# A change to a kernel

A Trainium2 kernel in Tile for eight cores. Each change is traced through the code before it is run; then its result is given, and at the end why.

## The inputs

From the reference program:

~~~python
kernel_name = 'mk_adaln_attn_ffn_d1_seqx_r4_66250a'
~~~

The reference program's inputs, by name, type and shape, before any split over the cores:

~~~text
x: bfloat16 [32, 256, 256]
cond_8: bfloat16 [32, 8]
L0_cond_W_base: bfloat16 [256, 256]
L0_cond_b_base: bfloat16 [256]
L0_cond_As: bfloat16 [8, 16, 256]
L0_cond_Bs: bfloat16 [8, 256, 16]
L0_attn_Wq: bfloat16 [256, 256]
L0_attn_Wk: bfloat16 [256, 256]
L0_attn_Wv: bfloat16 [256, 256]
L0_attn_Wb: bfloat16 [16, 256]
L0_attn_Wo: bfloat16 [256, 256]
L0_attn_conv_q: bfloat16 [256, 4]
L0_attn_conv_k: bfloat16 [256, 4]
L0_attn_conv_v: bfloat16 [256, 4]
L0_attn_o_norm_w: bfloat16 [16]
L0_cond2_weight: bfloat16 [8, 256, 256]
L0_cond2_mask: bfloat16 [256, 256]
L0_cond2_bias: bfloat16 [256]
L0_ffn_W_fc: bfloat16 [1024, 256]
L0_ffn_W_proj: bfloat16 [256, 1024]
~~~

## The kernel

This version passes the check below. Parts that the changes do not touch are left out, as marked.

~~~python
import numpy as np
import concourse.bass as bass
import concourse.tile as tile
from concourse import mybir
from concourse.replica_groups import PhysicalAddress, get_dma_mask_from_physical, logical_to_physical_core_id
F32 = mybir.dt.float32
BF = mybir.dt.bfloat16
ACT = mybir.ActivationFunctionType
ALU = mybir.AluOpType
AX = mybir.AxisListType
def input_shard_spec():
    ax = ("core_a", "core_b", "hbm")
    return {"x": (ax, None, None), "cond_8": (ax, None)}
def _lif_count(y):
    mem, n = 0.0, 0
    for _ in range(5):
# ... lines 17 to 19 left out
def _lif_thresholds():
    res = []
    for c in range(1, 6):
        lo, hi = 0.0, 4.0
        for _ in range(80):
            mid = 0.5 * (lo + hi)
            if _lif_count(mid) >= c:
                hi = mid
            else:
# ... lines 29 to 34 stand in the diff
    ones = (p[:, None] // 16 == p[None, :] // 16).astype(np.float64)
    ist = (p[:, None] % 16 == np.arange(16)[None, :]).astype(np.float64)
    tri = (np.arange(16)[None, :] >= p[:, None] % 16).astype(np.float64)
# ... lines 38 to 45 stand in the diff
    src = arm.pa
    dst_phys = logical_to_physical_core_id(base % 128, arm.node_id_4, trn_type="TRN2")
    dst = PhysicalAddress.from_phys(dst_phys, node_id=arm.node_id_4)
    return dst.pnc, dst.rid, get_dma_mask_from_physical(src.phys, dst_phys)
def _route_from(arm, base, r):
    a = logical_to_physical_core_id(base % 128 + r, arm.node_id_4, trn_type="TRN2")
    b = logical_to_physical_core_id(base % 128, arm.node_id_4, trn_type="TRN2")
    return get_dma_mask_from_physical(a, b)
def kernel(tc, ins, outs):
    nc = tc.nc
    NG, NB = 2, 2
    NN = 2 * NB
    out = outs[0]
    V, S, P, T, D = nc.vector, nc.scalar, nc.gpsimd, nc.tensor, nc.sync
    table = nc.inline_tensor(_const_table(), name="consts_tbl")
    from contextlib import ExitStack
# ... lines 62 to 79 stand in the diff
        D.dma_start(xn[:, 0:4, :], xsrc[:, 0:4, :])
        early0 = cp.tile([128, 8192], BF, name="early0", tag="exB1")
        early1 = cp.tile([128, 8192], BF, name="early1", tag="exC1")
        offs = [0, 0]
        def carve(which, n):
            o = offs[which]
            offs[which] += n
# ... lines 87 to 95 left out
        S.dma_start(as_n, ins["L0_cond_As"][:, :, :].flatten_outer_dims())
# ... lines 97 to 123 left out
        wfc_n = ld_rows("L0_ffn_W_fc", D, 1024)
        wpj_n = ld_rows("L0_ffn_W_proj", D, 256)
        def zeroed(tag):
            t = cp.tile([128, 64, 128], BF, name="ex" + tag, tag="ex" + tag)
            P.memset(t[:].rearrange("p a b -> p (a b)").bitcast(F32), 0.0)
            return t
        exA0 = zeroed("A0")
        with nc.allow_non_contiguous_dma("small parameter loads"):
            P.dma_start(y_bc[:], ins["cond_8"][:, :].flatten().unsqueeze(0).to_broadcast([128, 32]))
            P.dma_start(bias2[:], ins["L0_cond2_bias"][:].rearrange("(n p) -> p n", p=128))
            P.dma_start(onw[:], ins["L0_attn_o_norm_w"][:].unsqueeze(1))
        kqis = []
        for gi in range(NG):
            t = gp.tile([128, 3, 2, NB, 256], BF, name="kqi", tag=f"kqi{gi}")
            P.tensor_copy(t[:, 1].rearrange("p n b (i s) -> p (n b i) s", s=16), ist.unsqueeze(1).to_broadcast([128, 64, 16]))
            kqis.append(t)
        exA = [exA0, zeroed("A1")]
# ... lines 141 to 152 stand in the diff
        V.tensor_copy(bb32, bbase[:])
        def transposes(dst_view, blocks, scale=None, act=False):
            for i0 in range(0, len(blocks), 8):
                bl = blocks[i0:i0 + 8]
                pt = ps.tile([128, 8, 128], BF, name="tp", tag="mm")
                for j, a in enumerate(bl):
                    T.transpose(pt[:, j, :], a, ident)
                if act and scale is None:
                    S.copy(dst_view(i0, i0 + len(bl)), pt[:, 0:len(bl), :])
                elif scale is None:
                    V.tensor_copy(dst_view(i0, i0 + len(bl)), pt[:, 0:len(bl), :])
                else:
                    V.tensor_scalar(dst_view(i0, i0 + len(bl)), pt[:, 0:len(bl), :], scale, None, op0=ALU.mult)
        xT = cp.tile([128, 2, 4, 256], BF, name="xT")
        def do_xT(gi):
            for ct in range(2):
                pt = ps.tile([128, 4, 128], BF, name="tp", tag="mm")
                for j in range(4):
                    T.transpose(pt[:, j, :], xn[:, gi * 4 + j, ct * 128:(ct + 1) * 128], ident)
                V.tensor_copy(xT[:, ct, gi * 2:gi * 2 + 2, :].rearrange("p b l -> p (b l)"), pt[:].rearrange("p a b -> p (a b)"))
        def wT(name, nat, nrow, ncol, scale=None, act=False):
            t = cp.tile([128, ncol // 128, nrow], BF, name=name)
            R, C = nrow // 128, ncol // 128
            flat = t[:].rearrange("p c (r q) -> p (c r) q", q=128)
            transposes(lambda a, b: flat[:, a:b, :], [nat[:, r, c * 128:(c + 1) * 128] for c in range(C) for r in range(R)], scale, act)
            return t
        do_xT(0)
        asT = wT("asT", as_n.unsqueeze(1), 128, 256)
        wbT = wT("wbT", wb_n, 256, 256)
        bsT = wT("bsT", bs_n.rearrange("p n e r -> p n (e r)"), 256, 128)
        wtap = {}
        def make_tap(j, nat):
            dg = gp.tile([128, 2, 4, 128], BF, name=f"dg{j}", tag=f"s{(9, 12, 9)[j]}{(0, 0, 1)[j]}")
            V.tensor_tensor(dg[:].rearrange("p a k o -> p (a k) o"),
                            cv[:, j].rearrange("p a k -> p (a k)").unsqueeze(2).to_broadcast([128, 8, 128]),
                            ident.unsqueeze(1).to_broadcast([128, 8, 128]), op=ALU.mult)
            t = cp.tile([128, 2, 4, 256], BF, name=f"wtap{j}", tag=f"wtap{j}")
            for ot in range(2):
                for ct in range(2):
                    pb = bank()
                    T.matmul(pb[:], nat[:, ot, ct * 128:(ct + 1) * 128], dg[:, ot].rearrange("p k o -> p (k o)"), start=True, stop=True)
                    if ct:
                        S.copy(t[:, ct, :, ot * 128:(ot + 1) * 128], pb[:].rearrange("p (k o) -> p k o", k=4))
                    else:
                        V.tensor_copy(t[:, ct, :, ot * 128:(ot + 1) * 128], pb[:].rearrange("p (k o) -> p k o", k=4))
            wtap[j] = t
        make_tap(1, wk_n)
        wbetaT = cp.tile([128, 2, 16], BF, name="wbetaT")
        pt = ps.tile([128, 2, 16], BF, name="tp", tag="mm")
        for ct in range(2):
            T.transpose(pt[:, ct, :], wbeta_n[:, ct * 128:(ct + 1) * 128], cst[0:16, 0:16])
        V.tensor_copy(wbetaT[:], pt[:])
        w = {}
        def late_weights():
            V.tensor_copy(b232, bias2[:])
            po_ = bank("po_")
            T.matmul(po_[:, 0:1], rep16, onw[:], start=True, stop=True)
            V.tensor_copy(onw32, po_[:, 0:1])
            dy = carve(1, 4096).rearrange("p (g b o) -> p g b o", g=8, b=4)
            yv = y_bc[:].rearrange("p (b g) -> p b g", g=8)
            for g in range(8):
                P.tensor_tensor(dy[:, g], yv[:, :, g].unsqueeze(2).to_broadcast([128, 4, 128]),
                                ident.unsqueeze(1).to_broadcast([128, 4, 128]), op=ALU.mult)
            w["maskT"] = wT("maskT", mask_n, 256, 256, act=True)
            yield
            w["wfcT"] = wT("wfcT", wfc_n, 1024, 256, act=True)
            yield
            w["wpjT"] = wT("wpjT", wpj_n, 256, 1024, act=True)
            yield
            wbot = cp.tile([128, 2, 4, 256], BF, name="wbot")
            w["wbot"] = wbot
            for tt in range(2):
                for ot in range(2):
                    pb = bank()
                    for g in range(8):
                        T.matmul(pb[:], w2_n[:, g, ot, tt * 128:(tt + 1) * 128], dy[:, g].rearrange("p b o -> p (b o)"), start=(g == 0), stop=(g == 7))
                    wr = gp.tile([128, 512], F32, name="wr", tag="ln", bufs=2)
                    S.copy(wr[:], pb[:])
                    P.tensor_tensor(wbot[:, tt, :, ot * 128:(ot + 1) * 128], wr[:].rearrange("p (b o) -> p b o", b=4),
# ... lines 232 to 237 stand in the diff
            b0 = gi * NB
            pm = bank()
            for ct in range(2):
                T.matmul(pm[:], asT[:, ct, :], xT[:, ct, b0:b0 + NB, :].rearrange("p b l -> p (b l)"), start=(ct == 0), stop=(ct == 1))
            ms = gp.tile([128, NB, 256], BF, name="ms", tag=f"s11{gi}")
            for b in range(NB):
                S.activation(ms[:, b, :], pm[:, b * 256:(b + 1) * 256], ACT.Copy, scale=cond2x[:, b0 + b:b0 + b + 1])
            hT = gp.tile([128, 2, NB, 259], BF, name="hT", tag=f"s3{gi}")
            V.memset(hT[:, :, :, 0:3], 0.0)
            for ot in range(2):
                ph = bank()
                for ct in range(2):
                    T.matmul(ph[:], wbT[:, ct, ot * 128:(ot + 1) * 128], xT[:, ct, b0:b0 + NB, :].rearrange("p b l -> p (b l)"), start=(ct == 0), stop=False)
                T.matmul(ph[:], bsT[:, 0, ot * 128:(ot + 1) * 128], ms[:].rearrange("p b l -> p (b l)"), start=False, stop=True)
                V.tensor_scalar(hT[:, ot, :, 3:259], ph[:].rearrange("p (b l) -> p b l", b=NB), bb32[:, ot:ot + 1], None, op0=ALU.add)
# ... lines 253 to 294 stand in the diff
            n = 0
            for ct in range(2):
                for k in range(4):
                    T.matmul(pc[:], wtap[j][:, ct, k, ht * 128:(ht + 1) * 128], g["hT"][:, ct, :, k:k + 256], start=(n == 0), stop=(n == 7))
                    n += 1
            S.activation(dst, pc[:].rearrange("p (b l) -> p b l", b=NB), ACT.Silu)
        def stage_vv(gi):
            g = st[gi]
            vT = gp.tile([128, 2, NB, 256], BF, name="vT", tag=f"s3v{gi}" if False else f"s4{gi}")
            for ht in range(2):
                conv(g, 2, ht, vT[:, ht])
            P.tensor_tensor(vT[:].rearrange("p n b l -> p (n b l)"), vT[:].rearrange("p n b l -> p (n b l)"), g["rb"][:].rearrange("p n b l -> p (n b l)"), op=ALU.mult)
            g["vT"] = vT
        def stage_qq(gi):
            g = st[gi]
# ... lines 310 to 322 stand in the diff
            for h in range(8):
                sl = slice(16 * h, 16 * h + 16)
                D.dma_start(dst[sl, g0:g1, sl], sv[sl, g0:g1])
        def expand_v(dst, src, g0, g1):
            n = g1 - g0
            V.tensor_tensor(dst[:, g0:g1, :].rearrange("p g (h x) -> p g h x", x=16),
                            src.rearrange("p (g x) -> p g x", x=16)[:, g0:g1].unsqueeze(2).to_broadcast([128, n, 8, 16]),
                            ones16.rearrange("p (h x) -> p h x", x=16).unsqueeze(1).to_broadcast([128, n, 8, 16]), op=ALU.mult)
        def kf(gi, a):
            return st[gi]["kqi"][:, a].rearrange("p n b l -> p (n b l)")
        def stage_e1(gi):
            g = st[gi]
            expand(exA[gi], kf(gi, 0))
        def stage_g(gi):
            g = st[gi]
            A = exA[gi]
            kall = g["kqi"][:].rearrange("p a n b l -> p a (n b l)")
            gc = gp.tile([128, 16, NN, 16], BF, name="gc", tag=f"s1{gi}")
            kc = gp.tile([128, 16, NN, 16], BF, name="kc", tag=f"s2{gi}")
            for i4 in range(4):
                pg = bank()
                for i in range(4):
                    for n in range(NN):
                        grp = n * 16 + i4 * 4 + i
                        o0 = (i * NN + n) * 32
                        T.matmul(pg[:, o0:o0 + 32], A[:, grp, :], kall[:, 0:2, grp * 16:grp * 16 + 16], start=True, stop=True)
                pf = pg[:].rearrange("p (g a t) -> p g a t", a=2, t=16)
                sl = slice(i4 * 4, i4 * 4 + 4)
                if gi == 0:
                    V.tensor_scalar(gc[:, sl].rearrange("p i n t -> p (i n) t"), pf[:, :, 0, :], -1.0, None, op0=ALU.mult)
                else:
                    S.mul(gc[:, sl].rearrange("p i n t -> p (i n) t"), pf[:, :, 0, :], -1.0)
                S.copy(kc[:, sl].rearrange("p i n t -> p (i n) t"), pf[:, :, 1, :])
            g["kc"] = kc
            gii = gp.tile([128, 16, NN, 16], BF, name="gii", tag=f"s7{gi}")
            dg_ = dp.tile([8, 16, 16, 64], BF, name="dg_", tag="dg_")
            D.dma_start(dg_[:].rearrange("h s i x -> (h s) (i x)"), gc[:].rearrange("p i n t -> p (i n t)"))
            for h in range(8):
                D.dma_start(gii[16 * h:16 * h + 16].rearrange("i s n t -> i s (n t)"), dg_[h].rearrange("s i x -> i s x"))
            g["gii"] = gii
        def stage_qk(gi):
            g = st[gi]
            A = exA[gi]
            qf = kf(gi, 2)
            qc = gp.tile([128, 16, NN, 16], BF, name="qc", tag=f"s5{gi}")
            for half in range(2):
                pg = bank()
                for q in range(32):
                    grp = (q % NN) * 16 + half * 8 + q // NN
                    T.matmul(pg[:, q * 16:q * 16 + 16], A[:, grp, :], qf[:, grp * 16:grp * 16 + 16], start=True, stop=True)
                V.tensor_tensor(qc[:, half * 8:half * 8 + 8].rearrange("p i n t -> p (i n) t"), pg[:].rearrange("p (g t) -> p g t", t=16), tri.unsqueeze(1).to_broadcast([128, 32, 16]), op=ALU.mult)
            g["qc"] = qc
        def stage_e2(gi):
            g = st[gi]
            if exps[gi] is None:
                exps[gi] = [zeroed("B1"), zeroed("C1")]
            B, C = exps[gi]
            expand(B, g["vT"][:].rearrange("p n b l -> p (n b l)"))
        def stage_e3(gi):
            expand(exps[gi][1], st[gi]["kc"][:].rearrange("p i n t -> p (i n t)"))
        def stage_v(gi):
            g = st[gi]
            B, C = exps[gi]
            vc = gp.tile([128, 16, NN, 16], BF, name="vc", tag=f"s3{gi}")
            for half in range(2):
                pv_ = bank()
                for q in range(32):
                    i, n = half * 8 + q // NN, q % NN
# ... lines 391 to 397 stand in the diff
            P.tensor_copy(tt[:], eye16.unsqueeze(2).to_broadcast([128, 16, NN, 16]))
            for t in range(1, 16):
                pr = gp.tile([128, 15 * NN * 15], BF, name="pr", tag="pr")
                pv = pr[:, 0:t * NN * t].rearrange("p (j n s) -> p j n s", j=t, n=NN)
                V.tensor_tensor(pv, an[:, t, :, 0:t].unsqueeze(1).to_broadcast([128, t, NN, t]), tt[:, 0:t, :, 0:t], op=ALU.mult)
# ... lines 403 to 408 stand in the diff
                D.dma_start(dt_[h].rearrange("s i x -> i s x"), tt[16 * h:16 * h + 16].rearrange("i s n t -> i s (n t)"))
            D.dma_start(tcp[:].rearrange("p i n t -> p (i n t)"), dt_[:].rearrange("h s i x -> (h s) (i x)"))
            B = exps[gi][0]
            for h in range(8):
                sl = slice(16 * h, 16 * h + 16)
                D.dma_start(B[sl, :, sl], dt_[h].rearrange("s i (n t) -> s (i n) t", t=16))
            g["tcp"] = tcp
        def stage_w(gi):
            g = st[gi]
            B, C = exps[gi]
            tcp, vc = g["tcp"], g["vc"]
            wc = gp.tile([128, 16, NN, 16], BF, name="wc", tag=f"s1{gi}")
            for half in range(2):
                pw = bank()
                for q in range(32):
                    i, n = half * 8 + q // NN, q % NN
                    T.matmul(pw[:, q * 16:q * 16 + 16], C[:, i * NN + n, :], tcp[:, i, n, :], start=True, stop=True)
                if gi == 0:
                    S.mul(wc[:, half * 8:half * 8 + 8].rearrange("p i n t -> p (i n t)"), pw[:], -1.0)
                else:
                    V.tensor_scalar(wc[:, half * 8:half * 8 + 8].rearrange("p i n t -> p (i n t)"), pw[:], -1.0, None, op0=ALU.mult)
            expand(exA[gi], wc[:].rearrange("p i n t -> p (i n t)"))
            yield
            u0 = gp.tile([128, 16, NN, 16], BF, name="u0", tag=f"s12{gi}")
            for half in range(2):
                pw = bank()
                for q in range(32):
                    i, n = half * 8 + q // NN, q % NN
                    T.matmul(pw[:, q * 16:q * 16 + 16], B[:, i * NN + n, :], vc[:, i, n, :], start=True, stop=True)
                if gi == 0:
                    S.copy(u0[:, half * 8:half * 8 + 8].rearrange("p i n t -> p (i n t)"), pw[:])
                else:
                    V.tensor_copy(u0[:, half * 8:half * 8 + 8].rearrange("p i n t -> p (i n t)"), pw[:])
            g["u0"] = u0
        def stage_scan(gi):
            g = st[gi]
            A = exA[gi]
            B, C = exps[gi]
            cut = CUT * NN
            u0 = g["u0"]
            uc = gp.tile([128, 16, NN, 16], BF, name="uc", tag=f"s7{gi}")
# ... lines 450 to 467 stand in the diff
                    ui = u0[:, 0]
                if i < 15:
# ... lines 470 to 478 stand in the diff
                    expand(C, uc[:].rearrange("p i n t -> p (i n t)"), 0, cut)
        def stage_tail(gi):
            g = st[gi]
            B, C = exps[gi]
            expand_v(B, g["sc"][:].rearrange("p i n t -> p (i n t)"), CUT * NN, 64)
            expand_v(C, g["uc"][:].rearrange("p i n t -> p (i n t)"), CUT * NN, 64)
        def stage_out(gi, w):
            g = st[gi]
            A, E = exps[gi]
# ... lines 488 to 494 stand in the diff
                    n = ht * NB + b
                    for i in range(16):
                        o0 = b * 256 + i * 16
# ... lines 498 to 523 stand in the diff
            for ct in range(2):
                px = bank()
                for ht in range(2):
# ... lines 527 to 541 stand in the diff
            for ot in range(2):
                ph = bank()
                for b in range(NB):
                    for tt in range(2):
                        T.matmul(ph[:, b * 256:(b + 1) * 256], wbot[:, tt, b0 + b, ot * 128:(ot + 1) * 128], x2T[:, tt, b, :], start=(tt == 0), stop=(tt == 1))
                S.activation(h2[:, ot].rearrange("p b l -> p (b l)"), ph[:], ACT.Identity, bias=b232[:, ot:ot + 1])
                yield
            hfa = [cp.tile([128, 4, 512], BF, name="hf", tag=f"wtap{q}") for q in range(2)]
            hf = lambda f: hfa[f // 4][:, f % 4, :]
            for f in range(8):
                pf = bank()
                for ct in range(2):
                    T.matmul(pf[:], w["wfcT"][:, ct, f * 128:(f + 1) * 128], h2[:, ct].rearrange("p b l -> p (b l)"), start=(ct == 0), stop=(ct == 1))
                r = gp.tile([128, 512], BF, name="r", tag="sq", bufs=2)
                S.activation(r[:], pf[:], ACT.Relu)
# ... lines 557 to 563 stand in the diff
                    j = j2 * 2 + jj
# ... lines 565 to 595 stand in the diff
                pass
        def weave(main, side, n):
# ... lines 598 to 654 stand in the diff
~~~

## The check

Each version is built for the chip and then run in the instruction-level simulator with its race detector on. The run must end, and the outputs must be finite and agree with the reference within bounds. A version can fail by a data race, a semaphore race, a deadlock, NaN or inf, wrong values, a read of memory that it has not written, or a refusal by the build. The simulator fills memory that was never written with NaN and refuses most reads of bytes that still belong to an earlier tile. Tile gives a tile its slot at its first write; tiles of one tag take their slots in the order in which the code first writes them, while other ready work may be reordered; a deadlock over slots is found when the kernel is built.

## Change 1, to the kernel above

~~~diff
--- before.py
+++ after.py
@@ -29,6 +29,10 @@
                 lo = mid
         res.append(hi)
     return res
+def _sign_bias(th):
+    t = np.float32(th)
+    up = t if t > th else np.nextafter(t, np.float32(np.inf))
+    return -float(np.float32(2.0) * up - np.spacing(t))
 def _const_table():
     p = np.arange(128)
     ident = np.eye(128)
@@ -38,8 +42,9 @@
     eye16 = np.broadcast_to(np.eye(16).reshape(1, 256), (128, 256))
     sel = (np.arange(128)[None, :] // 16 == p[:, None]).astype(np.float64)
     sel16 = (np.arange(256)[None, :] // 16 == p[:, None]).astype(np.float64)
+    ind = np.concatenate([(p[:, None] // 16 + 8 * j == np.arange(16)[None, :]) for j in range(2)], axis=1).astype(np.float64)
     rep = (np.arange(128)[None, :] % 16 == p[:, None]).astype(np.float64)
-    return np.concatenate([ident, ones, ist, tri, eye16, sel, rep, sel16], axis=1).astype(np.float32)
+    return np.concatenate([ident, ones, ist, tri, eye16, sel, rep, sel16, ind, 5.0 * ident, 0.5 * ident], axis=1).astype(np.float32)
 NARM = 512
 CUT = 10
 def _route(arm, base):
@@ -62,18 +67,18 @@
     with ExitStack() as es:
         cp = es.enter_context(tc.sbuf_pool(name="cp", bufs=1))
         gp = es.enter_context(tc.sbuf_pool(name="gp", bufs=1))
-        ps = es.enter_context(tc.psum_pool(name="ps", bufs=4))
-        pu = es.enter_context(tc.psum_pool(name="pu", bufs=2))
-        pst = es.enter_context(tc.psum_pool(name="pst", bufs=1))
+        ps = es.enter_context(tc.psum_pool(name="ps", bufs=8))
         dp = es.enter_context(tc.tile_pool(name="dp", bufs=2, space=bass.MemorySpace.DRAM if hasattr(bass, "MemorySpace") else bass.MemoryType.DRAM))
         def bank(name="mm", dt=F32, w=512):
             return ps.tile([128, w], dt, name=name, tag="mm")
-        cst = cp.tile([128, 1056], BF, name="cst")
+        cst = cp.tile([128, 1344], BF, name="cst")
         P.dma_start(cst[:], table[:, :])
         ident, ones16 = cst[:, 0:128], cst[:, 128:256]
         ist, tri = cst[:, 256:272], cst[:, 272:288]
         sel8, rep16 = cst[0:8, 544:672], cst[0:16, 672:800]
         sel16 = cst[0:16, 800:1056]
+        ind = cst[:, 1056:1088].rearrange("p (a h) -> p a h", a=2)
+        ident5, identh = cst[:, 1088:1216], cst[:, 1216:1344]
         eye16 = cst[:, 288:544].rearrange("p (j t) -> p j t", j=16)
         xn = cp.tile([128, 8, 256], BF, name="xn")
         xsrc = ins["x"][:, :, :].rearrange("b (l p) c -> p (b l) c", p=128)
@@ -141,12 +146,13 @@
         exps = [[zeroed("B0"), zeroed("C0")], None]
         small = cp.tile([128, 16], F32, name="small")
         cond2x, bb32, b232, onw32 = small[:, 0:4], small[:, 4:6], small[:, 6:8], small[:, 8:9]
-        tiny = small[:, 9:10]
-        half_, nfloor, floor_ = small[:, 10:11], small[:, 11:12], small[:, 12:13]
-        V.memset(tiny, 1e-18)
+        half_, p2 = small[:, 9:10], small[:, 10:11]
+        thb = small[:, 11:16]
         V.memset(half_, 0.50000006)
-        V.memset(nfloor, -1.6e-17 * 16.0)
-        V.memset(floor_, 1.6e-17)
+        V.memset(p2, 0.2)
+        lif = _lif_thresholds()
+        for k in range(5):
+            V.memset(thb[:, k:k + 1], _sign_bias(lif[k]))
         pc_ = bank("pc_")
         T.matmul(pc_[:, 0:4], sel8, cond_n[:], start=True, stop=True)
         V.tensor_scalar(cond2x, pc_[:, 0:4], 2.0, None, op0=ALU.mult)
@@ -232,6 +238,9 @@
                                     w["maskT"][:, tt, ot * 128:(ot + 1) * 128].unsqueeze(1).to_broadcast([128, 4, 128]), op=ALU.mult)
                     yield
             w["woT"] = wT("woT", wo_n, 256, 256, scale=onw32)
+            wo5 = cp.tile([128, 2, 256], BF, name="wo5")
+            P.tensor_scalar(wo5[:], w["woT"][:], 5.0, None, op0=ALU.mult)
+            w["wo5"] = wo5
         st = [dict() for _ in range(NG)]
         def stage_qkv(gi):
             g = st[gi]
@@ -253,42 +262,36 @@
             pbt = bank()
             for ct in range(2):
                 T.matmul(pbt[0:16, :], wbetaT[:, ct, :], hT[:, ct, :, 3:259], start=(ct == 0), stop=(ct == 1))
-            th = gp.tile([16, 512], F32, name="th", tag="th", bufs=1)
+            th = gp.tile([16, 512], F32, name="th", tag="ln", bufs=2)
             S.activation(th[:], pbt[0:16, :], ACT.Tanh, scale=0.5)
             kqi = kqis[gi]
             g["kqi"], g["hT"] = kqi, hT
             ku = gp.tile([128, 2, NB, 256], BF, name="ku", tag=f"s1{gi}")
             for ht in range(2):
                 conv(g, 1, ht, ku[:, ht])
-            pks = []
+            pk = bank()
             for ht in range(2):
                 k2 = gp.tile([128, 512], BF, name="k2", tag="sq", bufs=2)
                 V.tensor_tensor(k2[:], ku[:, ht].rearrange("p b l -> p (b l)"), ku[:, ht].rearrange("p b l -> p (b l)"), op=ALU.mult)
-                pk = bank()
-                T.matmul(pk[:], ones16, k2[:], start=True, stop=True)
-                pks.append(pk)
+                T.matmul(pk[0:16, :], ind[:, ht, :], k2[:], start=(ht == 0), stop=(ht == 1))
             yield
+            ss = gp.tile([16, 512], F32, name="ss", tag="ln", bufs=2)
+            V.tensor_scalar(ss[:], pk[0:16, :], 1e-12, None, op0=ALU.max)
             S.activation(th[:], th[:], ACT.Ln, scale=0.5, bias=half_[0:16, :])
-            lns = []
-            for ht in range(2):
-                ln = gp.tile([128, 512], F32, name="ln", tag="ln", bufs=2)
-                S.activation(ln[:], pks[ht][:], ACT.Ln, bias=tiny)
-                lns.append(ln)
-            sb = gp.tile([16, 512], BF, name="sb", tag="sb", bufs=1)
-            S.activation(sb[:], th[:], ACT.Exp, scale=0.5)
-            rns = []
-            for ht in range(2):
-                rn = gp.tile([128, 512], BF, name="rn", tag="rn", bufs=2)
-                S.activation(rn[:], lns[ht][:], ACT.Exp, scale=-0.5)
-                rns.append(rn)
+            S.activation(ss[:], ss[:], ACT.Ln)
+            V.tensor_tensor(ss[:], ss[:], th[:], op=ALU.subtract)
+            sb = gp.tile([16, 2, 512], BF, name="sb", tag="sb", bufs=1)
+            S.activation(sb[:, 1, :], ss[:], ACT.Exp, scale=-0.5)
+            S.activation(sb[:, 0, :], th[:], ACT.Exp, scale=0.5)
             rb = gp.tile([128, 2, NB, 256], BF, name="rb", tag=f"s2{gi}")
             for ht in range(2):
                 pb = bank()
-                T.matmul(pb[:], sel16[:, ht * 128:(ht + 1) * 128], sb[:], start=True, stop=True)
-                kh = gp.tile([128, 512], BF, name="kh", tag="oc", bufs=2)
-                V.scalar_tensor_tensor(kh[:], rns[ht][:], 1e6, ku[:, ht].rearrange("p b l -> p (b l)"), op0=ALU.min, op1=ALU.mult)
+                T.matmul(pb[:], sel16[:, ht * 128:(ht + 1) * 128], sb[:, 1, :], start=True, stop=True)
+                V.tensor_tensor(kqi[:, 0, ht].rearrange("p b l -> p (b l)"), pb[:], ku[:, ht].rearrange("p b l -> p (b l)"), op=ALU.mult)
+            for ht in range(2):
+                pb = bank()
+                T.matmul(pb[:], sel16[:, ht * 128:(ht + 1) * 128], sb[:, 0, :], start=True, stop=True)
                 S.copy(rb[:, ht].rearrange("p b l -> p (b l)"), pb[:])
-                V.tensor_tensor(kqi[:, 0, ht].rearrange("p b l -> p (b l)"), kh[:], rb[:, ht].rearrange("p b l -> p (b l)"), op=ALU.mult)
             g["rb"] = rb
         def conv(g, j, ht, dst):
             pc = bank()
@@ -310,13 +313,13 @@
             kqi = g["kqi"]
             for ht in range(2):
                 conv(g, 0, ht, kqi[:, 2, ht])
-            eps = gp.tile([128, 2, 512], BF, name="eps", tag=f"s6{gi}")
+            eps = gp.tile([16, 512], F32, name="eps", tag=f"s6{gi}")
+            pq = bank()
             for ht in range(2):
                 q2 = gp.tile([128, 512], BF, name="q2", tag="sq", bufs=2)
                 P.tensor_tensor(q2[:], kqi[:, 2, ht].rearrange("p b l -> p (b l)"), kqi[:, 2, ht].rearrange("p b l -> p (b l)"), op=ALU.mult)
-                pq = bank()
-                T.matmul(pq[:], ones16, q2[:], start=True, stop=True)
-                S.activation(eps[:, ht, :], pq[:], ACT.Relu, scale=16e-6 * 16.0, bias=nfloor)
+                T.matmul(pq[0:16, :], ind[:, ht, :], q2[:], start=(ht == 0), stop=(ht == 1))
+            V.tensor_scalar(eps[:], pq[0:16, :], 16e-6 * 16.0, 1.6e-17 * 16.0, op0=ALU.mult, op1=ALU.max)
             g["eps"] = eps
         def expand(dst, src, g0=0, g1=64):
             sv = src.rearrange("p (g x) -> p g x", x=16)
@@ -391,7 +394,7 @@
                     T.matmul(pv_[:, q * 16:q * 16 + 16], B[:, n * 16 + i, :], ist, start=True, stop=True)
                 S.copy(vc[:, half * 8:half * 8 + 8].rearrange("p i n t -> p (i n t)"), pv_[:])
             g["vc"] = vc
-        def stage_sub(gi):
+        def stage_sub_a(gi):
             g = st[gi]
             an = g["gii"]
             tt = gp.tile([128, 16, NN, 16], BF, name="tt", tag=f"s9{gi}")
@@ -403,6 +406,10 @@
                 with nc.allow_low_precision("bf16 inverse entries"):
                     V.tensor_reduce(tt[:, 0:t, :, t], pv, axis=AX.X, op=ALU.add)
                 yield
+            g["tt"] = tt
+        def stage_sub_b(gi):
+            g = st[gi]
+            tt = g["tt"]
             tcp = gp.tile([128, 16, NN, 16], BF, name="tcp", tag=f"s4{gi}")
             dt_ = dp.tile([8, 16, 16, 64], BF, name="dt_", tag="dt_")
             for h in range(8):
@@ -450,18 +457,18 @@
             sc = gp.tile([128, 16, NN, 16], BF, name="sc", tag=f"s8{gi}")
             P.memset(sc[:, 0], 0.0)
             g["uc"], g["sc"] = uc, sc
-            pS = pst.tile([128, NN * 16], F32, name="pS", tag=f"pS{gi}")
+            pS = bank("pS")[:, 0:NN * 16]
             for i in range(16):
                 if i:
-                    pU = pu.tile([128, NN * 16], F32, name="pU", tag="pU")
+                    pU = bank("pU")[:, 0:NN * 16]
                     uf = u0[:, i].rearrange("p n t -> p (n t)")
                     for n in range(NN):
                         T.matmul(pU[:, n * 16:n * 16 + 16], A[:, i * NN + n, :], sc[:, i, n, :], start=(gi != 0 or n == 0), stop=(gi != 0), skip_group_check=(gi == 0))
                     if gi == 0:
-                        T.matmul(pU[:], ident, uf, start=False, stop=True, skip_group_check=True)
-                        S.copy(uc[:, i].rearrange("p n t -> p (n t)"), pU[:])
+                        T.matmul(pU, ident, uf, start=False, stop=True, skip_group_check=True)
+                        S.copy(uc[:, i].rearrange("p n t -> p (n t)"), pU)
                     else:
-                        V.tensor_tensor(uc[:, i].rearrange("p n t -> p (n t)"), pU[:], uf, op=ALU.add)
+                        V.tensor_tensor(uc[:, i].rearrange("p n t -> p (n t)"), pU, uf, op=ALU.add)
                     ui = uc[:, i]
                 else:
                     P.tensor_copy(uc[:, 0], u0[:, 0])
@@ -470,9 +477,9 @@
                     for n in range(NN):
                         T.matmul(pS[:, n * 16:n * 16 + 16], C[:, i * NN + n, :], ui[:, n, :], start=(i == 0 and n == 0), stop=(i == 14), skip_group_check=True)
                     if gi == 0:
-                        S.copy(sc[:, i + 1].rearrange("p n t -> p (n t)"), pS[:])
+                        S.copy(sc[:, i + 1].rearrange("p n t -> p (n t)"), pS)
                     else:
-                        V.tensor_copy(sc[:, i + 1].rearrange("p n t -> p (n t)"), pS[:])
+                        V.tensor_copy(sc[:, i + 1].rearrange("p n t -> p (n t)"), pS)
                 yield
                 if i == CUT - 1:
                     expand(B, sc[:].rearrange("p i n t -> p (i n t)"), 0, cut)
@@ -488,7 +495,8 @@
             kqi, qc, eps = g["kqi"], g["qc"], g["eps"]
             b0 = gi * NB
             onT = gp.tile([128, 2, 512], BF, name="onT", tag=f"s9{gi}")
-            ocs, pms = [], []
+            ocs = []
+            pm = bank()
             for ht in range(2):
                 po = bank()
                 for b in range(NB):
@@ -498,26 +506,21 @@
                         T.matmul(po[:, o0:o0 + 16], E[:, i * NN + n, :], qc[:, i, n, :], start=True, stop=(i == 0))
                         if i:
                             T.matmul(po[:, o0:o0 + 16], A[:, i * NN + n, :], kqi[:, 2, ht, b, i * 16:i * 16 + 16], start=False, stop=True)
-                    yield
                 oc = gp.tile([128, 512], BF, name="oc", tag="oc", bufs=2)
                 V.tensor_copy(oc[:], po[:])
                 o2 = gp.tile([128, 512], BF, name="o2", tag="sq", bufs=2)
                 S.activation(o2[:], po[:], ACT.Square)
-                pm = bank()
-                T.matmul(pm[:], ones16, o2[:], start=True, stop=False)
-                T.matmul(pm[:], ident, eps[:, ht, :], start=False, stop=True)
+                T.matmul(pm[0:16, :], ind[:, ht, :], o2[:], start=(ht == 0), stop=(ht == 1))
                 ocs.append(oc)
-                pms.append(pm)
-                yield
-            lns = []
-            for ht in range(2):
-                ln = gp.tile([128, 512], F32, name="ln", tag="ln", bufs=2)
-                S.activation(ln[:], pms[ht][:], ACT.Ln, scale=1.0 / 16.0, bias=floor_)
-                lns.append(ln)
-            for ht in range(2):
-                rn = gp.tile([128, 512], BF, name="rn", tag="rn", bufs=2)
-                S.activation(rn[:], lns[ht][:], ACT.Exp, scale=-0.5)
-                V.tensor_tensor(onT[:, ht, :], ocs[ht][:], rn[:], op=ALU.mult)
+            ss = gp.tile([16, 512], F32, name="ss", tag="ln", bufs=2)
+            V.tensor_tensor(ss[:], pm[0:16, :], eps[:], op=ALU.add)
+            S.activation(ss[:], ss[:], ACT.Ln, scale=1.0 / 16.0)
+            sb = gp.tile([16, 2, 512], BF, name="sb", tag="sb", bufs=1)
+            S.activation(sb[:, 0, :], ss[:], ACT.Exp, scale=-0.5)
+            for ht in range(2):
+                pb = bank()
+                T.matmul(pb[:], sel16[:, ht * 128:(ht + 1) * 128], sb[:, 0, :], start=True, stop=True)
+                V.tensor_tensor(onT[:, ht, :], pb[:], ocs[ht][:], op=ALU.mult)
             yield
             x2T = gp.tile([128, 2, NB, 256], BF, name="x2T", tag=f"s11{gi}")
             woT = w["woT"]
@@ -527,15 +530,6 @@
                     T.matmul(px[:], woT[:, ht, ct * 128:(ct + 1) * 128], onT[:, ht, :], start=(ht == 0), stop=False)
                 T.matmul(px[:], ident, xT[:, ct, b0:b0 + NB, :].rearrange("p b l -> p (b l)"), start=False, stop=True)
                 S.copy(x2T[:, ct].rearrange("p b l -> p (b l)"), px[:])
-                yield
-            xa = gp.tile([128, 4, 256], BF, name="xa", tag=f"s4{gi}")
-            for j2 in range(2):
-                px = bank()
-                for jj in range(2):
-                    j = j2 * 2 + jj
-                    for ht in range(2):
-                        T.matmul(px[:, jj * 256:(jj + 1) * 256], onT[:, ht, j * 128:(j + 1) * 128], woT[:, ht, :], start=(ht == 0), stop=(ht == 1))
-                V.tensor_tensor(xa[:, j2 * 2:j2 * 2 + 2, :].rearrange("p a c -> p (a c)"), px[:], xn[:, gi * 4 + j2 * 2:gi * 4 + j2 * 2 + 2, :].rearrange("p a c -> p (a c)"), op=ALU.add)
                 yield
             h2 = gp.tile([128, 2, NB, 256], BF, name="h2", tag=f"s12{gi}")
             wbot = w["wbot"]
@@ -557,7 +551,7 @@
                 V.tensor_tensor(hf(f), r[:], r[:], op=ALU.mult)
                 yield
             ob = gp.tile([128, 4, 256], BF, name="ob", tag=f"s5{gi}")
-            th = _lif_thresholds()
+            g["ob"] = ob
             for j2 in range(2):
                 py = bank()
                 for jj in range(2):
@@ -565,31 +559,43 @@
                     for f in range(8):
                         T.matmul(py[:, jj * 256:(jj + 1) * 256], hf(f)[:, j * 128:(j + 1) * 128], w["wpjT"][:, f, :], start=(f == 0), stop=(f == 7))
                     yield
-                acc = gp.tile([128, 512], BF, name="acc", tag="oc", bufs=2)
-                V.tensor_scalar(acc[:], py[:], th[0], None, op0=ALU.is_gt)
-                for k in range(1, 5):
-                    acc2 = gp.tile([128, 512], BF, name="acc", tag="oc", bufs=2)
-                    V.scalar_tensor_tensor(acc2[:], py[:], th[k], acc[:], op0=ALU.is_gt, op1=ALU.add)
-                    acc = acc2
-                V.scalar_tensor_tensor(ob[:, j2 * 2:j2 * 2 + 2, :].rearrange("p a c -> p (a c)"), acc[:], 0.2,
-                                       xa[:, j2 * 2:j2 * 2 + 2, :].rearrange("p a c -> p (a c)"), op0=ALU.mult, op1=ALU.add)
+                pa = bank()
+                for jj in range(2):
+                    j = j2 * 2 + jj
+                    sl = slice(jj * 256, (jj + 1) * 256)
+                    for ht in range(2):
+                        T.matmul(pa[:, sl], onT[:, ht, j * 128:(j + 1) * 128], w["wo5"][:, ht, :], start=(jj == 0 and ht == 0), stop=False, skip_group_check=True)
+                T.matmul(pa[:], ident5, xn[:, gi * 4 + j2 * 2:gi * 4 + j2 * 2 + 2, :].rearrange("p a c -> p (a c)"), start=False, stop=False, skip_group_check=True)
+                for k in range(5):
+                    mk = gp.tile([128, 512], BF, name="mk", tag="mk", bufs=3)
+                    if k in (1, 3):
+                        S.activation(mk[:], py[:], ACT.Sign, scale=2.0, bias=thb[:, k:k + 1])
+                        T.matmul(pa[:], identh, mk[:], start=False, stop=False, skip_group_check=True)
+                    else:
+                        V.tensor_scalar(mk[:], py[:], lif[k], None, op0=ALU.is_gt)
+                        T.matmul(pa[:], ident, mk[:], start=False, stop=(k == 4), skip_group_check=True)
+                S.activation(ob[:, j2 * 2:j2 * 2 + 2, :].rearrange("p a c -> p (a c)"), pa[:], ACT.Identity, scale=0.2, bias=p2)
+                g["half"] = j2
+                yield
             g["ob"] = ob
         ov = out[:, :, :].rearrange("(r b) (l p) c -> p r (b l) c", r=8, p=128)
-        def send(cc, gi):
+        def send(cc, gi, hf_):
             ob, land = st[gi]["ob"], lands[gi]
-            D.dma_start(ov[:, 0, gi * 4:gi * 4 + 4, :], ob[:])
+            a0, a1 = hf_ * 2, hf_ * 2 + 2
+            sem = cc.sems[gi * 2 + hf_]
+            D.dma_start(ov[:, 0, gi * 4 + a0:gi * 4 + a1, :], ob[:, a0:a1])
             for arm in tc.SwitchCoreId([mybir.EngineType.Pool], n=NARM):
                 rank = arm.logical % 8
                 base = arm.logical - rank
                 if rank:
                     pid_, rid_, mask = _route(arm, base)
-                    cc.remote_dma(land[:, rank - 1].rearrange("p a c -> p (a c)"), ob[:].rearrange("p a c -> p (a c)"),
-                                  remote_sem=cc.sems[gi], pid=pid_, routing_id=rid_, dma_engine_mask=mask)
+                    cc.remote_dma(land[:, rank - 1, a0:a1].rearrange("p a c -> p (a c)"), ob[:, a0:a1].rearrange("p a c -> p (a c)"),
+                                  remote_sem=sem, pid=pid_, routing_id=rid_, dma_engine_mask=mask)
                 else:
-                    if gi == 0:
+                    if gi == 0 and hf_ == 0:
                         cc.wait_entry_barrier(synchronizes=[t[:] for t in lands])
-                    cc.wait_inc(cc.sems[gi], sum(bin(_route_from(arm, base, r)).count("1") for r in range(1, 8)), acquire=[land[:]])
-                    for a in range(4):
+                    cc.wait_inc(sem, sum(bin(_route_from(arm, base, r)).count("1") for r in range(1, 8)), acquire=[land[:, :, a0:a1]])
+                    for a in range(a0, a1):
                         P.dma_start(ov[:, 1:8, gi * 4 + a, :], land[:, :, a, :])
         def run(gen):
             for _ in gen:
@@ -598,57 +604,45 @@
             for _ in main:
                 for _ in range(n):
                     next(side, None)
-        def steps(gen, n):
-            for _ in range(n):
-                next(gen, None)
         q0, q1 = stage_qkv(0), stage_qkv(1)
         next(q0)
+        do_xT(1)
         run(q0)
         stage_e1(0)
-        do_xT(1)
         next(q1)
         make_tap(2, wv_n)
+        run(q1)
+        stage_g(0)
+        stage_e1(1)
         stage_vv(0)
-        stage_g(0)
-        run(q1)
-        stage_e1(1)
+        stage_e2(0)
+        stage_e3(0)
+        stage_g(1)
+        run(stage_sub_a(0))
+        stage_vv(1)
         make_tap(0, wq_n)
-        lw = late_weights()
-        stage_e2(0)
-        stage_vv(1)
-        stage_qq(0)
-        stage_g(1)
-        stage_e3(0)
-        sub0, sub1 = stage_sub(0), stage_sub(1)
-        steps(lw, 3)
-        for _ in range(5):
-            next(sub0)
-            next(lw, None)
         stage_v(0)
-        run(sub0)
-        run(lw)
-        stage_qq(1)
-        stage_qk(0)
-        stage_qk(1)
+        stage_sub_b(0)
+        run(late_weights())
         stage_e2(1)
         stage_e3(1)
         stage_v(1)
-        wg = stage_w(0)
-        next(wg)
-        steps(sub1, 6)
-        run(wg)
-        weave(stage_scan(0), sub1, 1)
-        run(sub1)
-        wg = stage_w(1)
-        next(wg)
-        run(wg)
+        run(stage_sub_a(1))
+        run(stage_w(0))
+        run(stage_scan(0))
+        stage_sub_b(1)
+        run(stage_w(1))
+        stage_qq(0)
+        stage_qk(0)
+        stage_qq(1)
+        stage_qk(1)
+        run(stage_scan(1))
         stage_tail(0)
-        out0 = stage_out(0, w)
-        weave(stage_scan(1), out0, 1)
         stage_tail(1)
-        run(out0)
         lands = [cp.tile([128, 7, 4, 256], BF, name="land", tag=f"exA{gi}") for gi in range(NG)]
-        with tc.collective(replica_groups=[list(range(8))], shared_outs=[t[:] for t in lands], sems=NG) as cc:
-            send(cc, 0)
-            run(stage_out(1, w))
-            send(cc, 1)
+        with tc.collective(replica_groups=[list(range(8))], shared_outs=[t[:] for t in lands], sems=2 * NG) as cc:
+            for gi in range(NG):
+                o = stage_out(gi, w)
+                for _ in o:
+                    if "half" in st[gi]:
+                        send(cc, gi, st[gi].pop("half"))
~~~

### Trace

1. Hunks, in order.
 - `_sign_bias`: a float per threshold.
 - Table: adds `ind` (32 columns), `5.0 * ident` and `0.5 * ident`; `cst` goes from 1056 to 1344 columns.
 - PSUM: three pools become one, `ps` with `bufs=8`, tag `mm`.
 - `small`: columns 9, 10 and 11:16 become `half_`, `p2` and `thb`.
 - `wo5`: new [128,2,256] tile, written on Pool.
 - `stage_qkv`: head sums on 16 partitions (`ind`), `th`/`ss` in tag `ln`, `sb` [16,2,512].
 - `stage_qq`: `eps` [16,512] F32 in `s6{gi}`.
 - `stage_sub` is split into `stage_sub_a` and `stage_sub_b`.
 - Scan: `pS` and `pU` come from `mm`.
 - `stage_out`: 16-partition norm, `xa` removed, the spike count summed in `pa`, tag `mk` with 3 slots.
 - `send`: per half, with `2 * NG` semaphores.
 - Driver: stages reordered. `stage_vv`, `make_tap(0, …)`, `stage_qq` and `stage_qk` move later.

2. Table columns: 128+128+16+16+256+128+128+256 = 1056, then 32 to 1088, 128 to 1216 and 128 to 1344. The slices `cst[:, 1056:1088]`, `cst[:, 1088:1216]` and `cst[:, 1216:1344]` agree. `ind[:, ht, :]` maps partition p to head p//16 + 8·ht. `sel16[:, ht*128:(ht+1)*128]` sends head (ht·128+c)//16 back to column c, the same numbering. The values 5 and 0.5 are exact in bf16.

3. PSUM space: each `mm` tile is at most 2 KiB ([128,512] F32 or [128,8,128] BF), and eight of them fill the 8 banks the Trainium skill's PSUM page gives. `pS` keeps one bank for a whole scan and the `pU` tiles need others; seven remain, so holding `pS` alone blocks nothing.

4. `stage_qkv` arithmetic: `th` becomes ln β and `ss` becomes ln(max(Σk², 1e-12)) − ln β. Then `sb[:, 1]` = sqrt(β/Σk²) and `sb[:, 0]` = sqrt β. The 1e-12 floor equals the old cap of 1e6 on the reciprocal root. The multiply into `kqi[:, 0, ht]` has one PSUM input, `pb`, which is legal. Tag `ln` is written as th0, ss0, th1, ss1 in two slots, and each pair ends inside its own `run`.

5. Spike count: `pa` gets 5·(attention + x), plus three 0/1 masks, plus two masks of ±0.5. The last activation yields 0.2·pa + 0.2. The two half-signs together lack 1 against true masks, and 0.2·1 is the added `p2`. `start=(jj == 0 and ht == 0)` clears the bank's bits once; the jj = 1 columns then find clear bits and overwrite. `_sign_bias` in float32 may round its midpoint to a neighbour, which only affects a `py` exactly on that neighbour. No value fault here.

6. SBUF growth: `mk` 3072, `wo5` 1024, `cst` 576 and `sb` 1024 bytes are added; `th` 2048 and `rn` 2·1024 go away. Net is 1600 bytes per partition. The total cannot be formed, because declarations are left out.

7. Reorder, tag `s2{gi}`. `rb` has it, and `kc` in `stage_g` takes the same single slot. The driver now runs `stage_g(0)` before `stage_vv(0)`, yet `stage_vv` reads `g["rb"]`. Can `kc` ever get its slot? Its write waits for the Pool multiply in `stage_vv(0)`. Meanwhile `stage_g(0)` holds four `mm` banks (`pg` for i4 = 0..3), since each needs `S.copy(kc[:, sl]…)`. `stage_vv(0)` needs two more banks for `pc`, and 4+2 ≤ 8. Its inputs `hT`, `wtap[2]` and the free `s40` do not depend on `kc`, so the scheduler can move it ahead. This closes. The gi = 1 pair is the same, with only `stage_sub_a(0)`, which uses no bank, in between.

8. Tag `s90`. `tt` of gi = 0 is written in `stage_sub_a(0)`, and then `make_tap(0, wq_n)` writes `dg0` into the same tag. `tt` is released by the eight DMAs into `dt_` in `stage_sub_b(0)`, issued later. Those DMAs need only `tt`; the `dt_` tile itself waits on nothing in `make_tap(0)`. They can run ahead of `dg0`, so this closes too.

9. Tag `s30`. Writers: `hT = gp.tile([128, 2, NB, 259], BF, name="hT", tag=f"s3{gi}")` and then `vc = gp.tile([128, 16, NN, 16], BF, name="vc", tag=f"s3{gi}")`, in pool `gp` with `bufs=1`. Readers of `hT`: the `pbt` matmuls of `stage_qkv`, and every `conv`, through `g["hT"][:, ct, :, k:k + 256]`. `stage_qq(gi)` calls `conv(g, 0, ht, kqi[:, 2, ht])`. Before the change, `stage_qq(0)` stood ahead of `stage_v(0)` and `stage_qq(1)` ahead of `stage_v(1)`. Now `stage_v(0)` comes first, and `stage_qq(0)` stands after `run(stage_scan(0))` and `run(stage_w(1))`. So `vc0` cannot be written until the matmuls of `stage_qq(0)` have read `hT0`.

10. Can `stage_qq(0)` move ahead as `stage_vv` did? Its `conv` starts with `pc = bank()`, a tile of tag `mm`, and tiles of one tag are first written in code order. Between `stage_v(0)` and `stage_qq(0)` the code first-writes these `mm` tiles: two `pv_`, those of `late_weights`, two `pv_` of `stage_v(1)`, four `pw` of `stage_w(0)`, `pU` and `pS` of the scan, and `stage_w(1)`. The third `pw` of `stage_w(0)` is first written by `T.matmul(pw[:, q * 16:q * 16 + 16], B[:, i * NN + n, :], vc[:, i, n, :], …)`, which reads `vc0`.

11. The cycle: the `S.copy` into `vc0` waits for slot `s30`, held by `hT0`. `hT0` is released only after `stage_qq(0)`'s matmuls. Those write `pc`, whose turn in `mm` comes after the `u0` `pw`. That `pw` waits for `vc0`. Eight banks do not help, because the order within the tag blocks it, not only the count. The count tightens it too: both `pv_` of `stage_v(0)` stay held by the copies that cannot run.

12. gi = 1 has the same shape: `vc1` waits on `hT1`, last read in `stage_qq(1)`, while the `u0` matmuls of `stage_w(1)` read `vc1` earlier in `mm` order.

13. Remaining places, briefly. `lands` take `exA{gi}` after the scans and `stage_out` have been placed. `send` uses semaphore `gi * 2 + hf_`, 0 to 3, matching `2 * NG`. Each half is a disjoint slice `a0:a1` of `ob` and `land`. Rank 0 calls `wait_entry_barrier` once, at the first half of gi = 0. Nothing here comes ahead of the slot cycle.

14. Weighing: arithmetic, constants and sends hold as traced. The cycle on `s30` and `mm` follows from printed lines and holds on every schedule that keeps tag order, so it should be met while the kernel is built. The forecast is a deadlock over slots.

Verdict before the run: it deadlocks (chance of passing: 5 in 100).

### Result

The version deadlocked.

~~~text
concourse.bass_interp.DeadlockException: Deadlock detected!
Tile land_1949 (needed by I-1952, InstRemoteDMABroadcastHostgenTriggerAnt from kernel.py::643) is waiting for a slot of tag 'exA0' of pool 'cp' (bufs=1); all of that tag's slots are held by exA0_144.
Tile land_1950 (needed by I-1952, InstRemoteDMABroadcastHostgenTriggerAnt from kernel.py::643) is waiting for a slot of tag 'exA1' of pool 'cp' (bufs=1); all of that tag's slots are held by exA1_153.
Tile vc_708 (needed by I-742, InstTensorCopy from kernel.py::395) is waiting for a slot of tag 's30' of pool 'gp' (bufs=1); all of that tag's slots are held by hT_227.
Tile vc_935 (needed by I-969, InstTensorCopy from kernel.py::395) is waiting for a slot of tag 's31' of pool 'gp' (bufs=1); all of that tag's slots are held by hT_319.
If the tiles on a line above must be live at the same time, raise bufs= for their tag or give some of them another tag.
Core 0, ins I-1130, InstMatmult from kernel.py::444 deadlocked waiting for instruction I-742, InstTensorCopy from kernel.py::395 to complete in instruction I-1130
Core 0, ins I-1131, InstMatmult from kernel.py::444 deadlocked waiting for instruction I-742, InstTensorCopy from kernel.py::395 to complete in instruction I-1131
Core 0, ins I-1131, InstMatmult from kernel.py::444 deadlocked waiting for instruction I-1130, InstMatmult from kernel.py::444 to start in instruction I-1131
Core 0, ins I-1132, InstMatmult from kernel.py::444 deadlocked waiting for instruction I-1130, InstMatmult from kernel.py::444 to start in instruction I-1132
Core 0, ins I-1133, InstMatmult from kernel.py::444 deadlocked waiting for instruction I-1132, InstMatmult f
~~~

## Trying a fix

Steps 9 to 12 found it: `vc_708` waits for `s30` and `vc_935` for `s31`, each held by `hT`; I-1130 and I-1131 wait for copy I-742. The `land` lines follow from the stall. The repair must place each `stage_qq` before its `stage_v`. The message is cut.

~~~diff
--- before.py
+++ after.py
@@ -622,7 +622,9 @@
         stage_vv(1)
         make_tap(0, wq_n)
+        stage_qq(0)
         stage_v(0)
         stage_sub_b(0)
         run(late_weights())
+        stage_qq(1)
         stage_e2(1)
         stage_e3(1)
@@ -633,7 +635,5 @@
         stage_sub_b(1)
         run(stage_w(1))
-        stage_qq(0)
         stage_qk(0)
-        stage_qq(1)
         stage_qk(1)
         run(stage_scan(1))
~~~

Each `hT` now has its last `conv` placed in `mm` order ahead of the matmuls that need `vc`, so `s30` and `s31` free themselves. `eps` keeps its own tag and its old side of `late_weights`, which matters if left-out loads share that tag. `dg0` still waits for the DMAs of `stage_sub_b(0)`, which need no bank. No space is added. A second fault in the sends or an unprinted tag, hidden until now, is the main risk. Chance of passing: 82 in 100.

The patched version gave wrong values.

~~~text
AssertionError: relative error 2.814021e-01 > 2e-2
assert 0.28140214052202095 < 0.02
~~~

### A second try, on top of the first

The slot deadlock is gone, and a fault that it hid now shows. The message gives only a relative error of 0.281 against 2e-2, so the place is recounted from the code. `stage_e1` fills `exA[gi]` with the normalised keys. `stage_qk` multiplies `A[:, grp, :]` by the queries and needs those keys. `stage_w` ends its first part with `expand(exA[gi], wc[:]…)`, which replaces them, in another group order (`i * NN + n` instead of `n * 16 + i`). The change moved both `stage_qk` calls behind `run(stage_w(0))` and `run(stage_w(1))`, so `qc` is formed from `wc` for both groups, with nothing for a race check to see. Each `stage_qk` has to stand after its `stage_qq` and before its `stage_w`; the place behind `late_weights` also keeps the kernel's former order for the slot of `qc`.

~~~diff
--- before.py
+++ after.py
@@ -627,4 +627,6 @@
         run(late_weights())
         stage_qq(1)
+        stage_qk(0)
+        stage_qk(1)
         stage_e2(1)
         stage_e3(1)
@@ -635,6 +637,4 @@
         stage_sub_b(1)
         run(stage_w(1))
-        stage_qk(0)
-        stage_qk(1)
         run(stage_scan(1))
         stage_tail(0)
~~~

Both `qc` tiles are now formed while `exA[gi]` still holds keys, and the `wc` expansion waits for those reads. The four `pg` banks need only keys, queries and `tri`, so tag order closes no new cycle, and `s50` and `s51` stay occupied until `ob` as before. No space is added. The norm, the spike sum and the uses of `exps` recount correctly. A left-out line or a further hidden fault in the sends remains the risk. Chance of passing: 88 in 100.

The patched version passed the check.

The run confirms that the slot deadlock and the wrong values are both gone; the patched version was not run on a chip. The patch cures both faults by moving calls alone. The first try said that the repair must place each `stage_qq` before its `stage_v`, which is too strict: a tag of its own for `vc` would also take away the wait for `hT`, at the cost of SBUF. It gives up the late place of `stage_qq` and `stage_qk` behind the scan of group 0. No run parts the hunks by group. `rb` and `kc`, in `s2{gi}`, still rely on `stage_vv` running ahead.

## Why change 1 failed

By the check's own statement, a slot is given at the first write and first writes of one tag go in code order; before the change each `stage_qq` preceded its `stage_v`. The return edge through `mm` was a deduction, and the first try bears it out.

The second fault has another rule: a read gets what the last write before it in the code left. Before the change both `stage_qk` calls stood ahead of `stage_w(0)`.

On a chip. The build stops while the instructions are being ordered, so no program exists and nothing reaches a chip.

The trace in hindsight. The forecast of a deadlock was right, by the right cause; steps 9 to 12 decided it. It was not the only fault. Step 1 lists `stage_qk` as moved later, but no step follows what `exA[gi]` holds at that point, so step 14 weighs the values without it. The first try missed it too.

Step 6's sum holds for the printed tiles. `sb` grows from 1024 to 2048 bytes, so its 1024 is already the growth; 3072 + 1024 + 576 + 1024 bytes added less 4096 leave 1600. `eps` stays at 2048, and the tag of the removed `xa` stays in use by `tcp`.

Steps 7 and 8 rest on the scheduler moving ready work ahead. The patched version keeps the tags and the order of both pairs and passes, so both close there.

Step 13 is false where it puts the `lands` after `stage_out`. The message gives line 643 as the place that needs them, which is the `with tc.collective(...)` line; it stands after the scans but before either `stage_out` in the code.

To carry over. When stages are reordered in a Tile kernel, list for every tag whose slots are reused the last reader of the tile that gives up the slot and the first writer of the tile that takes it, and check that no order within another tag, in PSUM or SBUF, forces that reader behind a user of the new tile. Then do the same for every buffer that is rewritten in place: each reader has to stay between the write it needs and the next one.
